# A change to a kernel

A Trainium2 kernel in Tile. Each change is traced through the code before it is run; then its result is given, and at the end why.

## The inputs

From the reference program:

~~~python
kernel_name = 'mk_xattn_seq_d1_seqx_r4_95ed9b'
~~~

The reference program's inputs, by name, type and shape:

~~~text
x: float32 [4, 512, 512]
ctx_2048: float32 [4, 512, 512]
mask_BxS2_bf1: bool [4, 512]
L0_xattn_ln1_w: float32 [512]
L0_xattn_ln1_b: float32 [512]
L0_xattn_q_w: float32 [512, 512]
L0_xattn_q_b: float32 [512]
L0_xattn_k_w: float32 [512, 512]
L0_xattn_k_b: float32 [512]
L0_xattn_v_w: float32 [512, 512]
L0_xattn_v_b: float32 [512]
L0_xattn_cproj_w: float32 [512, 512]
L0_xattn_cproj_b: float32 [512]
L0_xattn_ln2_w: float32 [512]
L0_xattn_ln2_b: float32 [512]
L0_xattn_fc_w: float32 [512, 2048]
L0_xattn_fc_b: float32 [2048]
L0_xattn_proj_w: float32 [2048, 512]
L0_xattn_proj_b: float32 [512]
~~~

## The kernel

This version passes the check below.

~~~python
from contextlib import ExitStack
import numpy as np
import concourse.bass as bass
import concourse.tile as tile
from concourse import mybir
from concourse.bass import ts
from concourse.masks import make_identity
from concourse._compat import with_exitstack
F32 = mybir.dt.float32
U8 = mybir.dt.uint8
AF = mybir.ActivationFunctionType
ALU = mybir.AluOpType
PSUM = bass.MemoryType.PSUM
FMAX = float(np.finfo(np.float32).max)
EPS = 1e-5
P = 128
B, L, D, H = 4, 512, 512, 16
HD = D // H
INNER = 4 * D
NT = L // P
ND = D // P
NG = ND
HG = H // NG
NF = INNER // P
NQ = 4
FQ = NF // NQ
NI = P // HD
NW = B * NG
SPLIT = 1
FIRST = 2
IN_G = (1, 3, 5, 7)
IN_XE = (25, 27, 29, 31)
BY_ROW = ((1, 1), (1, 3))
BY_ACT = ((1, 2),)
NORM_ACT = BY_ACT + ((2, 0), (2, 1))
MW = 8
WARM = 9
PW = 2 * NT * HG * HD
LN1W, LN1B, QB, KB, LN2W, LN2B, FCB = 0, 4, 8, 12, 16, 20, 24
NVEC = 24 + NF
@with_exitstack
def xattn_block(ctx: ExitStack, tc: tile.TileContext, x, rawT, encT, mask, q_w, k_w, v_w, c_w, fc_w, p_w, vecs, rows, out):
    nc = tc.nc
    scale = float(np.float32(1.0) / np.sqrt(HD).astype(np.float32))
    def pools(stack, **bufs):
        return [stack.enter_context(tc.tile_pool(name=n, bufs=k)) for n, k in bufs.items()]
    const, keep, hids, tiles, small = pools(ctx, const=1, keep=1, hids=4, tiles=4, small=4)
    dram = ctx.enter_context(tc.tile_pool(name="dram", bufs=1, space=bass.MemoryType.DRAM))
    att = ctx.enter_context(ExitStack())
    one, two, five = pools(att, one=1, two=2, five=5)
    banks = [ctx.enter_context(tc.tile_pool(name=n, bufs=4, space=PSUM)) for n in ("ps_acc", "ps_last")]
    ctx.enter_context(tc.manual_schedule())
    ident = const.tile([P, P], F32, tag="ident", name="ident")
    vec = const.tile([P, NVEC], F32, tag="vec", name="vec")
    row = const.tile([P, 3, D], F32, tag="row", name="row")
    m8 = one.tile([P, L], U8, tag="m8", name="m8")
    nhalf = const.tile([P, NT], F32, tag="nhalf", name="nhalf")
    rn, rnT = (const.tile([P, HD], F32, tag=n, name=n) for n in ("rn", "rnT"))
    qb = const.tile([P, NG], F32, tag="qb", name="qb")
    wc = one.tile([P, ND, D], F32, tag="wc", name="wc")
    xe = one.tile([P, NI * (PW + 2 * HD)], F32, tag="xe", name="xe")
    gt = const.tile([P, NI * (PW + 2 * HD)], F32, tag="gt", name="gt")
    eT, xT = (xe[:, i * ND * L : (i + 1) * ND * L].rearrange("p (d l) -> p d l", d=ND) for i in range(2))
    gT = [gt[:, i * FQ * L : (i + 1) * FQ * L].rearrange("p (k l) -> p k l", k=FQ) for i in range(2)]
    pbt = const.tile([P, NF * D], F32, tag="pbt", name="pbt")
    ptt = const.tile([P, 3 * (NF // 2) * (D // 2)], F32, tag="ptt", name="ptt")
    pb = pbt.rearrange("p (c i n) -> p c i n", c=NF // 2, i=2)
    pt = ptt.rearrange("p (s c n) -> p s c n", s=3, c=NF // 2)
    ys = const.tile([P, 3, 2, L // 2], F32, tag="ys", name="ys")
    wsum = const.tile([P, 2, 3, 2, P], F32, tag="wsum", name="wsum")
    def k_q(w, i):
        n = w % 4 * 2 + i
        return pbt[:, n * D : (n + 1) * D]
    def mlp_w(n):
        n = n % MW + MW
        return pbt[:, n * D : (n + 1) * D]
    def score_tile():
        n = count[2] % 6
        count[2] += 1
        n = n // 2 * 4 + n % 2
        return ptt[:, n * D : (n + 1) * D]
    def score_pair():
        n = (count[2] - 1) % 6 // 2 * 4
        return ptt[:, n * D : (n + 2) * D]
    def kqv_w(w, i):
        n = 4 * i + 2 + w % 2
        return ptt[:, n * D : (n + 1) * D].rearrange("p (d f) -> p d f", d=ND)
    S = {"gelu": []}
    count = [0, 0, 0, 0, 0, 0]
    Q = [nc.sync]
    def acc_tile(name):
        n = count[5]
        count[5] += len(banks) > 1
        return banks[n // 4 % len(banks)].tile([P, D], F32, tag="acc", name=name)
    def ln_stat(key, t, src):
        if t == 0:
            S["mv", key] = small.tile([P, NT, 2], F32, tag="mv", name=f"mv{key[0]}_{key[1]}")
        st = small.tile([P, 6], F32, tag="st", name=f"st{key[0]}_{key[1]}_{t}")
        nc.vector.bn_stats(st, src)
        nc.vector.bn_aggr(S["mv", key][:, t, :], st)
    def ln_rs(key):
        ve = small.tile([P, NT], F32, tag="ve", name=f"ve{key[0]}_{key[1]}")
        nc.gpsimd.tensor_scalar(ve, S["mv", key][:, :, 1], EPS, 1.0, ALU.add, ALU.mult)
        if key in BY_ROW:
            rs, nm = rn[:, :NT], rn[:, NT : 2 * NT]
            nc.gpsimd.tensor_tensor(rs, ve, nhalf, ALU.pow)
            nc.gpsimd.tensor_tensor(nm, S["mv", key][:, :, 0], rs, ALU.mult)
            nc.gpsimd.tensor_scalar(nm, nm, -1.0, 0.0, ALU.mult, ALU.add)
            return
        rs = small.tile([P, NT], F32, tag="rs", name=f"rs{key[0]}_{key[1]}")
        nc.gpsimd.tensor_tensor(rs, ve, nhalf, ALU.pow)
        S["rs", key] = rs
        if key in NORM_ACT:
            nm = small.tile([P, NT], F32, tag="nm", name=f"nm{key[0]}_{key[1]}")
            nc.gpsimd.tensor_tensor(nm, S["mv", key][:, :, 0], rs, ALU.mult)
            nc.gpsimd.tensor_scalar(nm, nm, -1.0, 0.0, ALU.mult, ALU.add)
            S["nm", key] = nm
    def ln_norm(key, t, dst, src):
        if key in NORM_ACT and (key, t) != ((2, 0), 3):
            nc.scalar.activation(
                dst, src, AF.Identity, bias=S["nm", key][:, t : t + 1], scale=S["rs", key][:, t : t + 1]
            )
            return
        nc.vector.tensor_scalar(
            dst, src, S["mv", key][:, t, 0:1], S["rs", key][:, t : t + 1], ALU.subtract, ALU.mult
        )
    def ln_turn(key, d, xn, dst):
        w, bi = (LN1W, LN1B) if key[0] == 1 else (LN2W, LN2B)
        tp = acc_tile(f"tp{key[0]}_{key[1]}_{d}")
        for t in range(NT):
            nc.tensor.transpose(tp[:, ts(t, P)], xn[t][:, ts(d, P)], ident)
        wd, bd = vec[:, w + d : w + d + 1], vec[:, bi + d : bi + d + 1]
        if d in (1, 2) and key not in BY_ACT:
            nc.vector.tensor_scalar(dst[:, d, :], tp, wd, bd, ALU.mult, ALU.add)
        else:
            nc.scalar.activation(dst[:, d, :], tp, AF.Identity, bias=bd, scale=wd)
    def queue(b):
        return Q[0] if b else nc.sync
    def load_enc(b):
        for d in range(ND):
            queue(b).dma_start(out=eT[:, d, :], in_=encT[b, ts(d, P), :])
    def load_x(b):
        S["xn", b] = [tiles.tile([P, D], F32, tag="xn", name=f"xn1_{b}_{t}") for t in range(NT)]
        for t in range(NT):
            queue(b).dma_start(out=S["xn", b][t], in_=x[b, ts(t, P), :])
    def ln1(b, part):
        xn = S["xn", b]
        for t in range(NT):
            if part == 2:
                ln_norm((1, b), t, xn[t], xn[t])
            elif t // 2 == part:
                ln_stat((1, b), t, xn[t])
        if part == 1:
            ln_rs((1, b))
    def load_raw(b):
        S["xn", b] = [tiles.tile([P, L], F32, tag="xn", name=f"raw_{b}_{d}") for d in range(ND)]
        for d in range(ND):
            nc.sync.dma_start(out=S["xn", b][d], in_=rawT[b, ts(d, P), :])
    def store_rn(b):
        nc.vector.transpose(rnT, rn)
        d = S["rn", b] = dram.tile([2, L], F32, tag=f"rn{b}", name=f"rn{b}")
        for i in range(NI):
            nc.sync.dma_start(
                out=d.rearrange("a (t i q) -> i (a t) q", i=NI, q=HD)[i], in_=rnT[i * HD : i * HD + 2 * NT, :]
            )
    def load_rn(b):
        S["rows", b] = [hids.tile([P, L], F32, tag="hid2", bufs=2, name=f"rn_{b}_{i}") for i in range(2)]
        for i in range(2):
            nc.sync.dma_start(out=S["rows", b][i], in_=S["rn", b][i : i + 1, :].broadcast_to([P, L]))
    def ln1_rows(b, *ds):
        for d in ds:
            for i, op in enumerate((ALU.mult, ALU.add)):
                nc.gpsimd.tensor_tensor(S["xn", b][d], S["xn", b][d], S["rows", b][i], op)
    def ln1_affine(b):
        for d in range(ND):
            nc.scalar.activation(
                xT[:, d, :], S["xn", b][d], AF.Identity,
                bias=vec[:, LN1B + d : LN1B + d + 1], scale=vec[:, LN1W + d : LN1W + d + 1],
            )
    def ln1_turn(b, d):
        ln_turn((1, b), d, S["xn", b], xT)
    def load_mask(b, queue):
        queue.dma_start(out=m8, in_=mask[b : b + 1, :].broadcast_to([P, L]))
    def make_mb(b):
        mb = one.tile([P, L], F32, tag="mb", name=f"mb_{b}")
        nc.vector.tensor_scalar(mb, m8, 0.0, FMAX, ALU.is_equal, ALU.mult)
        if b + 1 < B:
            load_mask(b + 1, nc.gpsimd)
        S["mb", b] = mb
    def load_w(w, queue=None, names=("wk", "wq", "wv")):
        if w >= NW:
            return
        g = w % NG
        for i, (n, src) in enumerate((("wk", k_w), ("wq", q_w), ("wv", v_w))):
            if n in names:
                S[n, w] = kqv_w(w, i)
                (queue or Q[0]).dma_start(out=S[n, w], in_=src[:, g, :, :])
    def prep_k(w):
        b, g = divmod(w, NG)
        kT = k_q(w, 0)
        acc = acc_tile(f"acck_{w}")
        for d in range(ND):
            nc.tensor.matmul(acc, S["wk", w][:, d, :], eT[:, d, :], start=(d == 0), stop=(d == ND - 1))
        load_w(w + 2, names=("wk",))
        nc.scalar.activation(kT, acc, AF.Identity, bias=vec[:, KB + g : KB + g + 1], scale=1.0)
        S["kT", w] = kT
    def prep_q(w):
        b, g = divmod(w, NG)
        qT = k_q(w, 1)
        parts = [slice(0, L)] if w else [slice(0, 2 * P), slice(2 * P, L)]
        for c in parts:
            acc = acc_tile(f"accq_{w}_{c.start}")[:, c]
            for d in range(ND):
                nc.tensor.matmul(acc, S["wq", w][:, d, :], xT[:, d, c], start=(d == 0), stop=(d == ND - 1))
            nc.scalar.activation(qT[:, c], acc, AF.Identity, bias=qb[:, g : g + 1], scale=-scale)
        load_w(w + 2, names=("wq",))
        S["qT", w] = qT
    def prep_v(w):
        b = w // NG
        v = five.tile([P, NT, P], F32, tag="v", name=f"v_{w}")
        acc = acc_tile(f"accv_{w}")
        for t in range(NT):
            for d in range(ND):
                nc.tensor.matmul(
                    acc[:, ts(t, P)], eT[:, d, ts(t, P)], S["wv", w][:, d, :],
                    start=(d == 0), stop=(d == ND - 1),
                )
        load_w(w + 2, names=("wv",))
        nc.scalar.copy(v, acc.rearrange("p (t f) -> p t f", t=NT))
        S["v", w] = v
        if w:
            v_bias(w)
    def v_bias(w):
        v, bias = S["v", w], row[:, 2, ts(w % NG, P)]
        nc.gpsimd.tensor_tensor(v, v, bias[:, None, :].broadcast_to([P, NT, P]), ALU.add)
    def scores(w, qt):
        qT, kT = S["qT", w], S["kT", w]
        S["sc", w, qt] = [acc_tile(f"sc_{w}_{qt}_{h}") for h in range(HG)]
        for h in range(HG):
            r = slice(h * HD, (h + 1) * HD)
            nc.tensor.matmul(S["sc", w, qt][h], qT[r, ts(qt, P)], kT[r, :], start=True, stop=True)
    def soften(w, qt, *heads):
        for h in heads:
            s = score_tile()
            mn = small.tile([P, 1], F32, tag="mn", bufs=2 * HG, name=f"mn_{w}_{qt}_{h}")
            nc.vector.tensor_tensor_reduce(
                out=s, in0=S["sc", w, qt][h], in1=S["mb", w // NG], scale=1.0, scalar=FMAX,
                op0=ALU.add, op1=ALU.min, accum_out=mn,
            )
            nc.scalar.activation(s, s, AF.Exp, bias=mn, scale=-1.0, accum_out=S["sums", w][:, qt, h : h + 1])
            if h % 2:
                S["ps", w, qt, h // 2] = score_pair()
    def turn(w, qt, k):
        tb = S["tb", w, qt // 2]
        tv = tb[:, :, :PW].rearrange("p j (a t h q) -> p a h t j q", a=2, t=NT, h=HG)
        nc.vector.transpose(tv[:, qt % 2, 2 * k : 2 * k + 2], S["ps", w, qt, k])
    def block(w, half, fill, pairs, mid):
        q0, q1 = 2 * half, 2 * half + 1
        if half == 0:
            S["sums", w] = small.tile([P, NT, HG], F32, tag="sums", name=f"sums_{w}")
        tb = S["tb", w, half] = two.tile([P, NI, PW + 2 * HD], F32, tag="tb", name=f"tb_{w}_{half}")
        scores(w, q0)
        scores(w, q1)
        soften(w, q0, 0, 1, 2, 3)
        run(mid)
        soften(w, q1, 0, 1)
        turn(w, q0, 0)
        turn(w, q0, 1)
        soften(w, q1, 2, 3)
        fill(0)
        turn(w, q1, 0)
        rs = small.tile([P, 2, HG], F32, tag="rsum", name=f"rsum_{w}_{half}")
        nc.vector.reciprocal(rs, S["sums", w][:, 2 * half : 2 * half + 2, :])
        rr = one.tile([P, 2, HG, HD], F32, tag="rr", name=f"rr_{w}_{half}")
        nc.scalar.copy(rr, rs[:, :, :, None].broadcast_to([P, 2, HG, HD]))
        if not pairs:
            gelus()
        turn(w, q1, 1)
        nc.vector.transpose(
            tb[:, :, PW:].rearrange("p j (a q) -> p a j q", a=2), rr.rearrange("p a h d -> p (a h d)")
        )
        waiting.append((w, half))
        last = w == NW - 1 and half
        if last:
            exchange()
        fill(1)
        if not last:
            exchange()
        fill(2)
    waiting, held = [], {}
    def target(w, half):
        pair = 2 * w + half
        return "gt" if pair in IN_G else "xe" if pair in IN_XE else "pT"
    def exchange():
        while waiting and target(*waiting[0]) not in held:
            w, half = waiting.pop(0)
            held[target(w, half)] = w, half
            copies(w, half)
    def copies(w, half):
        tb, to = S["tb", w, half], target(w, half)
        if to == "pT":
            pT = one.tile([P, NI, PW + 2 * HD], F32, tag="pT", name=f"pT_{w}_{half}")
        else:
            pT = (gt if to == "gt" else xe).rearrange("p (i n) -> p i n", i=NI)
        for i in range(NI):
            nc.gpsimd.tensor_copy(pT[ts(i, HD), i], tb[ts(i, HD), i])
        for d in range(1, NI):
            for i in (0, 2, 1, 3):
                j = (i + d) % NI
                nc.sync.dma_start(out=pT[ts(j, HD), i], in_=tb[ts(i, HD), j])
        S["pT", w, half] = pT
    def attend(w, half):
        b, g = divmod(w, NG)
        if g == 0 and half == 0:
            S["oT", b] = one.tile([P, NG, L], F32, tag="oT", name=f"oT_{b}")
        v, pT = S["v", w], S["pT", w, half]
        av = acc_tile(f"av_{w}_{half}")
        o = S["oT", b][:, g, ts(half, 2 * P)]
        shape, kw = "p (a i q) -> p a i q", dict(a=2, i=NI)
        pv = pT[:, :, :PW].rearrange("p i (a t h q) -> p t h a i q", a=2, t=NT, h=HG)
        p = [[pv[:, t, h] for h in range(HG)] for t in range(NT)]
        r = pT[:, :, PW:].rearrange("p i (a q) -> p a i q", a=2)
        for t in range(NT):
            for h in range(HG):
                nc.tensor.matmul(
                    av[ts(h, HD), : 2 * P].rearrange(shape, **kw), v[:, t, ts(h, HD)], p[t][h],
                    start=(t == 0), stop=(t == NT - 1),
                )
        o, a = o.rearrange(shape, **kw), av[:, : 2 * P].rearrange(shape, **kw)
        nc.vector.tensor_tensor(o, a, r, ALU.mult)
        del held[target(w, half)]
        exchange()
    def add_row(h, i):
        nc.gpsimd.tensor_tensor(h, h, row[:, i, :], ALU.add)
    def stays(b, t):
        return b == 0 or b == SPLIT and t < 2
    def load_h(b, *ts_):
        if ("xa", b) not in S:
            S["xa", b] = dram.tile([L, D], F32, tag=f"xa{b}", name=f"xa{b}")
        for t in ts_:
            if b == B - 1:
                S["h", b, t] = k_q(t // 2, t % 2)
            else:
                pool, tag, n = (tiles, "xn", 4) if not stays(b, t) else (hids, "hid2", 2) if b else (hids, "hid", 4)
                S["h", b, t] = pool.tile([P, D], F32, tag=tag, bufs=n, name=f"h_{b}_{t}")
            Q[0].dma_start(out=S["h", b, t], in_=x[b, ts(t, P), :])
            if stays(b, t):
                S["hid", b, t] = S["h", b, t]
    def c_bias(b):
        for t in range(NT):
            add_row(S["h", b, t], 0)
    def cproj(b, t):
        h = S["h", b, t]
        acc = acc_tile(f"accc_{b}_{t}")
        for g in range(NG):
            nc.tensor.matmul(acc, S["oT", b][:, g, ts(t, P)], wc[:, g, :], start=(g == 0), stop=(g == NG - 1))
        nc.vector.tensor_tensor(h, acc, h, ALU.add)
        if not stays(b, t):
            (nc.sync if b == B - 1 else nc.gpsimd).dma_start(out=S["xa", b][ts(t, P), :], in_=h)
    def load_xn(b):
        for t in range(NT):
            S["h", b, t] = tiles.tile([P, D], F32, tag="xn", name=f"hn_{b}_{t}")
            Q[0].dma_start(out=S["h", b, t], in_=S["xa", b][ts(t, P), :])
    def load_hid(b, ts_):
        for t in ts_:
            if ("hid", b, t) not in S:
                S["hid", b, t] = hids.tile([P, D], F32, tag="hid", name=f"hid_{b}_{t}")
            Q[0].dma_start(out=S["hid", b, t], in_=S["xa", b][ts(t, P), :])
        for t in ts_:
            add_row(S["hid", b, t], 1)
    def stat2(b, t):
        ln_stat((2, b), t, S["h", b, t])
    def norm2(b, t):
        h = S["h", b, t]
        y = tiles.tile([P, D], F32, tag="xn", name=f"xn2_{b}_{t}") if stays(b, t) else h
        S.setdefault(("yn", b), {})[t] = y
        ln_norm((2, b), t, y, h)
    def proj_bias(b):
        for t in range(NT):
            if stays(b, t):
                add_row(S["hid", b, t], 1)
    def ln2_turn(b, d):
        if d == 0:
            S["yT", b] = keep.tile([P, ND, L], F32, tag="yT", name=f"yT_{b}")
        ln_turn((2, b), d, S["yn", b], S["yT", b])
    def fcs(b, *cs):
        return [("fc", b, c) for c in cs]
    def pjs(b, q, *ts_):
        return [("p", b, q, t) for t in ts_ or range(NT)]
    products = fcs(0, 0, 1, 2, 3) + pjs(0, 0) + fcs(0, 4, 5) + pjs(0, 1) + fcs(0, 6, 7) + pjs(0, 2)
    products += fcs(SPLIT, 0) + pjs(0, 3) + fcs(SPLIT, 1, 2, 3) + pjs(SPLIT, 0) + pjs(SPLIT, 1)
    last_use, done = {}, 0
    for name, b, i, *_ in products:
        n = 2 if name == "fc" else FQ
        done += 2 if name == "fc" else 1
        last_use |= {(name, b, f): done - 1 for f in range(i * n, (i + 1) * n)}
    weights = [(*k, n) for k, n in last_use.items()]
    weights += [("p", SPLIT, FIRST * FQ + k, None) for k in range(MW)]
    def load_mlp():
        while count[0] < len(weights) and (count[0] < MW or weights[count[0] - MW][3] < count[1]):
            name, b, f, _ = weights[count[0]]
            w = mlp_w(count[0])
            if name == "fc":
                w = w.rearrange("p (d f) -> p d f", d=ND)
            Q[0].dma_start(out=w, in_=fc_w[:, f, :, :] if name == "fc" else p_w[ts(f, P), :])
            S[name + "w", b, f] = w
            count[0] += 1
    NP = NF // 2
    HL = L // 2
    def sub(o, x0, x1, engine=None):
        (engine or nc.vector).tensor_tensor(o, x0, x1, ALU.subtract)
    def add(engine, o, x0, x1):
        engine.tensor_tensor(o, x0, x1, ALU.add)
    def a_sums(a11, a12, a21, a22, s1, s2, s3, s4, engine=None):
        add(engine or nc.vector, s1, a21, a22)
        sub(s3, a11, a21, engine)
        sub(s2, s1, a11, engine)
        sub(s4, a12, s2, engine)
    def b_sums(b11, b12, b21, b22, t1, t2, t3, t4):
        sub(t1, b12, b11)
        sub(t2, b22, t1)
        sub(t3, b22, b12)
        sub(t4, b21, t2)
    def y_blocks(b):
        return [S["yT", b][:, 2 * k : 2 * k + 2, j * HL : (j + 1) * HL] for k in range(2) for j in range(2)]
    def y_sums(b):
        y11, y12, y21, y22 = y_blocks(b)
        e = nc.gpsimd if b == SPLIT else nc.vector
        sub(ys[:, 0], y12, y11)
        sub(ys[:, 1], y22, ys[:, 0])
        sub(y12, y22, y12, e)
        sub(ys[:, 2], y21, ys[:, 1], e)
    def acc_half(name):
        return acc_tile(name).rearrange("p (i l) -> p i l", i=2)
    def gelus(q=None):
        for item in list(S["gelu"]):
            if q in (None, item[0]):
                S["gelu"].remove(item)
                item[1]()
    def fc_seven(b, c, g, a, s, half, q=None):
        y11, t3, y21, y22 = y_blocks(b)
        t1, t2, t4 = (ys[:, i] for i in range(3))
        s1, s2, s3, s4 = s
        q1, q26 = (acc_half(f"{n}_{b}_{c}") for n in ("q1", "q26"))
        q57, q34 = (half(f"{n}_{b}_{c}") for n in ("q57", "q34"))
        p1 = small.tile([P, HL], F32, tag="p1", bufs=1, name=f"p1_{b}_{c}")
        g = g.rearrange("p i (j l) -> p (i j) l", j=2)
        def product(o, x, y):
            for k in range(2):
                nc.tensor.matmul(o, x[:, k], y[:, k], start=(k == 0), stop=(k == 1))
        product(q1[:, 0], a[0][:, 0:2], y11)
        nc.scalar.copy(p1, q1[:, 0])
        gelus()
        product(q26[:, 0], a[0][:, 2:4], y21)
        product(q26[:, 1], s2, t2)
        add(nc.vector, g[:, 0:4:3], q26, p1[:, None, :].broadcast_to([P, 2, HL]))
        product(q57[:, 1], s3, t3)
        product(q57[:, 0], s1, t1)
        u2 = g[:, 3:4]
        add(nc.vector, g[:, 1:3], q57, u2.broadcast_to([P, 2, HL]))
        add(nc.vector, g[:, 3], q57[:, 0], g[:, 2])
        product(q34[:, 0], s4, y22)
        product(q34[:, 1], a[1][:, 2:4], t4)
        add(nc.vector, g[:, 1:3], q34, g[:, 1:3])
        def gelu():
            for i in range(2):
                f = 2 * c + i
                h = g[:, 2 * i : 2 * i + 2]
                nc.scalar.activation(h, h, AF.Gelu_apprx_tanh, bias=vec[:, FCB + f : FCB + f + 1], scale=1.0)
        S["gelu"].append((q, gelu))
        if q is None:
            gelus()
    sums_dram = dram.tile([NP, P, 4, 2, P], F32, tag="ws", name="ws")
    fc_pairs = [(0, c) for c in range(NP)] + [(SPLIT, c) for c in range(FIRST * FQ // 2)]
    def raw_pair(b, c):
        return [S["fcw", b, 2 * c + i] for i in range(2)]
    def fc_sums():
        while count[3] < len(fc_pairs) and count[3] < count[4] + 2:
            b, c = fc_pairs[count[3]]
            if ("fcw", b, 2 * c + 1) not in S:
                return
            x, y = raw_pair(b, c)
            s = wsum[:, count[3] % 2]
            a_sums(x[:, :2], x[:, 2:], y[:, :2], y[:, 2:], s[:, 0], s[:, 1], y[:, :2], s[:, 2], nc.gpsimd)
            if b == 0:
                nc.gpsimd.dma_start(out=sums_dram[c, :, :3], in_=s)
                nc.gpsimd.dma_start(out=sums_dram[c, :, 3], in_=y[:, :2])
            S["ws", b, c] = s[:, 0], s[:, 1], y[:, :2], s[:, 2]
            count[3] += 1
    def fc_by_pair(b, c):
        q, k = divmod(2 * c, FQ)
        fc_seven(b, c, gT[q % 2][:, k : k + 2, :], raw_pair(b, c), S["ws", b, c], acc_half, q % 2)
        count[1] += 2
        count[4] += 1
        load_mlp()
        fc_sums()
    def proj(b, q, t):
        gelus(q % 2)
        acc = acc_tile(f"accp_{b}_{q}_{t}")
        for k in range(FQ):
            nc.tensor.matmul(
                acc, gT[q % 2][:, k, ts(t, P)], S["pw", b, q * FQ + k], start=(k == 0), stop=(k == FQ - 1)
            )
        h = S["hid", b, t]
        nc.vector.tensor_tensor(h, acc, h, ALU.add)
        if q == NQ - 1:
            (nc.gpsimd if b == 0 else nc.sync).dma_start(out=out[b, ts(t, P), :], in_=h)
        count[1] += 1
        load_mlp()
        fc_sums()
    wa = [gt[:, i * 2048 : i * 2048 + 1024].rearrange("p (i d f) -> p i d f", i=2, d=ND) for i in range(2)]
    ws = [gt[:, i * 2048 + 1024 : i * 2048 + 2048].rearrange("p (i k f) -> p i k f", i=4, k=2) for i in range(2)]
    def load_wa(c):
        nc.sync.dma_start(out=wa[c % 2][:, 0], in_=fc_w[:, 2 * c, :, :])
        nc.sync.dma_start(out=wa[c % 2][:, 1, 2:], in_=fc_w[:, 2 * c + 1, 2:, :])
        nc.sync.dma_start(out=ws[c % 2], in_=sums_dram[c])
    def p_sums(c):
        c = slice(c, c + 2)
        b11, b12, b21, b22 = (pb[:, c, k, j * HL : (j + 1) * HL] for k in range(2) for j in range(2))
        b_sums(b11, b12, b21, b22, pt[:, 0, c], pt[:, 1, c], b12, pt[:, 2, c])
    def last_mlps():
        last, = pools(ctx, last=1)
        ps_last = banks.pop()
        assert count[5] % 8 < 4
        count[5] = 0
        ga = last.tile([P, NP, 2, L], F32, tag="ga", name="ga")
        gs = last.tile([P, 3, NP, HL], F32, tag="gs", name="gs")
        hl = last.tile([P, NT, D], F32, tag="hl", name="hl")
        for t in range(NT):
            S["hid", SPLIT + 1, t] = hl[:, t]
        p1p, u2p, u3p = (last.tile([P, 2, HL], F32, tag=n, name=n) for n in ("p1p", "u2p", "u3p"))
        p1s = last.tile([P, 2, P], F32, tag="p1s", name="p1s")
        tt = last.tile([P, 4, 3, NP // 2, P], F32, tag="tt", name="tt")
        w_more = wsum.rearrange("p a s k f -> p (a s k) f")
        x_more = [
            gt[:, n : n + NP // 2 * P].rearrange("p (c n) -> p c n", c=NP // 2) for n in (1024, 1536, 3072)
        ]
        def more(i):
            return [w_more[:, 4 * n : 4 * n + 4] if i == 4 else tt[:, i, n] for n in range(3)]
        def quarters(m):
            return [m[:, i * NP // 2 : (i + 1) * NP // 2, ts(j, P)] for i in range(2) for j in range(2)]
        def w_sums(i, w):
            w11, w12, w21, w22 = quarters(w)
            t1, t2, t4 = more(i)
            return [lambda o=o, x=x, y=y: sub(o, x, y) for o, x, y in (
                (t1, w12, w11), (t2, w22, t1), (w12, w22, w12), (t4, w21, t2)
            )]
        def x_sums(x, free):
            x11, x21, x12, x22 = quarters(x)
            s1, s2, s4 = free if isinstance(free, list) else quarters(free)[:3]
            add(nc.vector, s1, x21, x22)
            sub(s2, s1, x11)
            sub(x21, x11, x21)
            sub(s4, x12, s2, nc.gpsimd)
        def forty_nine(b, name, o, x, w, free, i):
            x11, s3, x12, x22 = quarters(x)
            s1, s2, s4 = free if isinstance(free, list) else quarters(free)[:3]
            w11, t3, w21, w22 = quarters(w)
            t1, t2, t4 = more(i)
            r1, r26 = (acc_tile(f"{n}{name}_{b}").rearrange("p (i n) -> p i n", i=4) for n in ("r1", "r26"))
            r57, r34 = (
                half_tile(f"{n}{name}_{b}").rearrange("p i (j n) -> p (i j) n", j=2) for n in ("r57", "r34")
            )
            o = o.rearrange("p t (j n) -> p (t j) n", j=2)
            p1 = p1s[:, i % 2]
            def product(r, x, w):
                for c in range(NP // 2):
                    nc.tensor.matmul(r, x[:, c], w[:, c], start=(c == 0), stop=(c == NP // 2 - 1))
            product(r1[:, 0], x11, w11)
            nc.scalar.copy(p1, r1[:, 0])
            product(r26[:, 0], x12, w21)
            product(r26[:, 1], s2, t2)
            add(nc.vector, o[:, 0:4:3], r26[:, :2], p1[:, None, :].broadcast_to([P, 2, P]))
            product(r57[:, 1], s3, t3)
            product(r57[:, 0], s1, t1)
            add(nc.vector, o[:, 1:3], r57[:, :2], o[:, 3:4].broadcast_to([P, 2, P]))
            add(nc.vector, o[:, 3], r57[:, 0], o[:, 2])
            product(r34[:, 0], s4, w22)
            product(r34[:, 1], x22, t4)
            add(nc.vector, o[:, 1:3], r34[:, :2], o[:, 1:3])
        def half_tile(name):
            return ps_last.tile([P, D], F32, tag="acc", name=name).rearrange("p (i l) -> p i l", i=2)
        def g_sums(c):
            c = slice(c, c + 2)
            a11, a12, a21, a22 = (ga[:, c, k, j * HL : (j + 1) * HL] for j in range(2) for k in range(2))
            a_sums(a11, a12, a21, a22, gs[:, 0, c], gs[:, 1, c], a21, gs[:, 2, c])
        def fc_pair(b, c):
            fc_seven(b, c, ga[:, c], [wa[c % 2][:, i] for i in range(2)],
                     [ws[c % 2][:, i] for i in (0, 1, 3, 2)], half_tile)
        def project(b, pairs, sums, turns, middle):
            g11, g12, g21, g22 = (ga[:, :, k, j * HL : (j + 1) * HL] for j in range(2) for k in range(2))
            b11, b12, b21, b22 = (pb[:, :, k, j * HL : (j + 1) * HL] for k in range(2) for j in range(2))
            t1, t2, t3, t4 = pt[:, 0], pt[:, 1], b12, pt[:, 2]
            s1, s2, s3, s4 = gs[:, 0], gs[:, 1], g21, gs[:, 2]
            def product(o, a, w, ts_=range(2)):
                for t in ts_:
                    for c in pairs:
                        nc.tensor.matmul(
                            o[:, t], a[:, c, ts(t, P)], w[:, c], start=(c == pairs[0]), stop=(c == pairs[-1])
                        )
            def hid(i, j, t):
                return S["hid", b, 2 * i + t][:, j * HL : (j + 1) * HL]
            def join(engine, i, j, src):
                for t in range(2):
                    add(engine, hid(i, j, t), src[:, t], hid(i, j, t))
            def store(i, j):
                for t in range(2):
                    nc.sync.dma_start(out=out[b, ts(2 * i + t, P), j * HL : (j + 1) * HL], in_=hid(i, j, t))
            q1 = acc_half(f"q1p_{b}")
            steps = [(t, c) for c_ in (pairs[:-1], pairs[-1:]) for t in range(2) for c in c_]
            for n, (t, c) in enumerate(steps):
                nc.tensor.matmul(
                    q1[:, t], g11[:, c, ts(t, P)], b11[:, c],
                    start=n == 0, stop=c == pairs[-1], skip_group_check=t > 0,
                )
            nc.scalar.copy(p1p, q1)
            sums()
            if b > SPLIT:
                x_sums(g12, x_more)
                x_sums(s4, g11)
                forty_nine(b, "2", u3p, g12, b21, x_more, 4)
                if b < B - 1:
                    load_wa(0)
                    load_wa(1)
                turns()
                join(nc.gpsimd, 0, 0, p1p)
                join(nc.gpsimd, 0, 0, u3p)
                store(0, 0)
                x_sums(s2, g12)
                forty_nine(b, "3", u3p, s4, b22, g11, 0)
                join(nc.gpsimd, 0, 1, u3p)
                split(2)
                x_sums(s3, s4)
                forty_nine(b, "6", u2p, s2, t2, g12, 1)
                add(nc.vector, u2p, u2p, p1p)
                x_sums(s1, s2)
                split(4)
                forty_nine(b, "7", u3p, s3, t3, s4, 2)
                add(nc.vector, u3p, u3p, u2p)
                for i, j, src in ((0, 1, u2p), (1, 0, u3p), (1, 1, u3p)):
                    join(nc.gpsimd, i, j, src)
                forty_nine(b, "5", p1p, s1, t1, s2, 3)
                join(nc.vector, 0, 1, p1p)
                join(nc.vector, 1, 1, p1p)
            else:
                q2 = acc_half(f"q2p_{b}")
                product(q2, g12, b21)
                turns()
                q3 = half_tile(f"q3p_{b}")
                product(q3, s4, b22)
                join(nc.vector, 0, 0, q2)
                join(nc.gpsimd, 0, 0, p1p)
                store(0, 0)
                q6 = acc_half(f"q6p_{b}")
                product(q6, s2, t2)
                add(nc.vector, u2p, q6, p1p)
                join(nc.vector, 0, 1, q3)
                q7 = half_tile(f"q7p_{b}")
                product(q7, s3, t3)
                add(nc.vector, u3p, q7, u2p)
                for i, j, src in ((0, 1, u2p), (1, 0, u3p), (1, 1, u3p)):
                    join(nc.gpsimd, i, j, src)
                q5 = half_tile(f"q5p_{b}")
                product(q5, s1, t1)
                join(nc.vector, 0, 1, q5)
                join(nc.vector, 1, 1, q5)
            store(0, 1)
            store(1, 1)
            middle()
            q4 = half_tile(f"q4p_{b}"), acc_half(f"q4p_{b}")
            for t in range(2):
                product(q4[t], g22, t4, (t,))
                add(nc.vector, hid(1, 0, t), q4[t][:, t], hid(1, 0, t))
                nc.sync.dma_start(out=out[b, ts(2 + t, P), :HL], in_=hid(1, 0, t))
        half = FIRST * FQ // 2
        to_split = (
            w_sums(4, pb[:, :, 1, :HL]) + w_sums(0, pb[:, :, 1, HL:]) + w_sums(1, pt[:, 1])
            + w_sums(2, pb[:, :, 0, HL:]) + w_sums(3, pt[:, 0])
        )
        def split(n):
            for _ in range(min(n, len(to_split))):
                to_split.pop(0)()
        for b, pairs, new in (
            (SPLIT, range(half, NP), range(half)), (SPLIT + 1, range(NP), ()), (SPLIT + 2, range(NP), ())
        ):
            for c in pairs:
                split(2 if b == B - 2 and c < NP - 1 else 0)
                fc_pair(b, c)
                if c + 2 < NP:
                    load_wa(c + 2)
                elif b == SPLIT:
                    load_wa(c + 2 - NP)
                if new:
                    n = (c - half + 2) % half
                    for i in range(2):
                        nc.sync.dma_start(out=pb[:, n, i, :], in_=p_w[ts(2 * n + i, P), :])
                if c % 2 == 0 and c != pairs[0]:
                    g_sums(c - 2)
                if (b, c) == (B - 1, half - 1):
                    load_hid(b, range(NT))
                if b == B - 3 and c < NP - 1:
                    stat2(B - 1, c - pairs[0])
                if b == B - 2:
                    if c == 0:
                        stat2(b + 1, NT - 1)
                        ln_rs((2, b + 1))
                    for t in {4: (0,), 5: (1, 2), 7: (3,)}.get(c, ()):
                        norm2(b + 1, t)
            g_sums(NP - 2)
            def sums(b=b, new=new):
                for c in new[::2]:
                    p_sums(c)
                if new:
                    load_hid(b + 1, range(NT))
            def turns(b=b):
                if b + 1 < B:
                    run(turns2(b + 1))
                if b == SPLIT:
                    load_xn(B - 1)
            def middle(b=b):
                if b + 1 < B:
                    y_sums(b + 1)
            project(b, pairs, sums, turns, middle)
    CHAIN, TURN = 3.4, 0.5
    def do(fn):
        return [(0.0, fn)]
    def next_(fn):
        return [(0.01, fn)]
    def A(w):
        if w >= NW:
            return []
        return [
            (CHAIN, lambda: prep_k(w)),
            (CHAIN, lambda: prep_q(w)),
            (CHAIN, lambda: prep_v(w)),
        ]
    def C(b):
        return [(CHAIN, lambda t=t: cproj(b, t)) for t in range(NT)]
    def turns1(b):
        return [(TURN, lambda d=d: ln1_turn(b, d)) for d in range(ND)]
    def turns2(b):
        return [(TURN, lambda d=d: ln2_turn(b, d)) for d in range(ND)]
    def inputs(b):
        ln = [(0.0, lambda part=part: ln1(b, part)) for part in range(3)]
        return do(lambda: load_x(b)), ln, turns1(b), do(lambda: load_enc(b))
    def run(work, budget=None):
        spent = 0.0
        while work and (budget is None or spent + work[0][0] / 2 <= budget):
            cost, fn = work.pop(0)
            fn()
            spent += cost
        return spent
    load_w(0, nc.sync, ("wk",))
    nc.scalar.dma_start(out=vec, in_=vecs)
    make_identity(nc, ident)
    nc.gpsimd.memset(nhalf, -0.5)
    nc.gpsimd.memset(rn, 0.0)
    load_enc(0)
    load_w(0, nc.sync, ("wv",))
    load_x(0)
    load_w(1, nc.sync, ("wk",))
    load_w(0, nc.sync, ("wq",))
    warm = acc_tile("warm")
    for _ in range(WARM):
        nc.tensor.matmul(warm[:, :P], ident, ident, start=True, stop=True)
    nc.sync.dma_start(out=row, in_=rows[None, :, :].broadcast_to([P, 3, D]))
    load_mask(0, nc.sync)
    load_w(1, nc.sync, ("wv", "wq"))
    for t in range(NT):
        nc.sync.dma_start(out=gt[:, ts(t, D)], in_=x[1, ts(t, P), :])
    for part in range(3):
        ln1(0, part)
    prep_k(0)
    prep_v(0)
    prep_k(1)
    run(turns1(0))
    load_raw(1)
    load_h(0, *range(NT))
    nc.sync.dma_start(out=wc, in_=c_w)
    load_mlp()
    make_mb(0)
    nc.vector.tensor_scalar(qb, vec[:, QB : QB + NG], 0.0, -scale, ALU.add, ALU.mult)
    for t in range(NT):
        ln_stat((1, 1), t, gt[:, ts(t, D)])
    ln_rs((1, 1))
    prep_q(0)
    v_bias(0)
    mlp = [
        (2 * CHAIN * 7 / 8, lambda i=i: fc_by_pair(*i)) if name == "fc" else (CHAIN, lambda i=i: proj(*i))
        for name, *i in products
    ]
    def some(n):
        taken = []
        while n > 0:
            n -= 1 if mlp[0][0] == CHAIN else 2
            taken.append(mlp.pop(0))
        assert n == 0
        return taken
    def hid_(b, *ts_):
        return do(lambda: load_hid(b, ts_))
    def h_(b, *ts_):
        return do(lambda: load_h(b, *ts_))
    def cb(b):
        return do(lambda: c_bias(b))
    def pb_(b):
        return do(lambda: proj_bias(b))
    def rs(b):
        return do(lambda: ln_rs((2, b)))
    def stat(b, *ts_):
        return do(lambda: [stat2(b, t) for t in ts_])
    def norm(b, *ts_):
        return do(lambda: [norm2(b, t) for t in ts_])
    ahead, mids, fills = {}, {}, {}
    def put(p, *work, before=(), mid=()):
        work = [item for part in work for item in part]
        ahead[p], mids[p] = list(before), list(mid)
        fills[p] = work
    k2, q2, v2 = A(2)
    k3, q3, v3 = A(3)
    k4, q4, v4 = A(4)
    k5, q5, v5 = A(5)
    k6, q6, v6 = A(6)
    put(0, [(CHAIN, lambda: prep_v(1)), v2], do(lambda: store_rn(1)), [k2])
    put(1, [k3, (0.0, lambda: prep_q(1)), (CHAIN, lambda: (prep_v(3), load_enc(1), load_rn(1)))])
    put(2, [q2], [k4], do(lambda: ln1_rows(1, 0, 1)))
    put(3, [q3, v4], do(lambda: ln1_rows(1, 2, 3)))
    put(4, [k5, v5], do(lambda: ln1_affine(1)))
    put(5, [q4, q5])
    put(6, [k6, q6])
    x1, x2, x3, x4 = inputs(2)
    k, q, v = A(7)
    c, t2 = C(0), turns2(0)
    put(7, [v6, k], cb(0))
    put(8, x1, [q, v], x4)
    put(9, c[:1], do(lambda: attend(3, 1)), x2[:2], c[1:2], x2[2:], stat(0, 0), c[2:3], stat(0, 1),
        c[3:], stat(0, 2), x3, stat(0, 3), rs(0))
    k, q, v = A(8)
    put(10, [k], norm(0, 0, 1), [v], norm(0, 2, 3), do(fc_sums), [q], t2)
    k, q, v = A(9)
    put(11, [k, v], some(2), pb_(0), mid=do(lambda: y_sums(0)))
    x1, x2, x3, x4 = inputs(3)
    put(12, [q], some(2), x1)
    k, q, v = A(10)
    put(13, [k], x2[:1], some(2), [v], x2[1:2], do(lambda: load_raw(3)))
    put(14, do(lambda: store_rn(3)), [q], do(lambda: load_rn(3)), some(2))
    put(15, some(4))
    k, q, v = A(11)
    put(16, do(lambda: ln1_rows(3, *range(ND))), [k, q], some(2))
    put(17, h_(1, 0, 1), [v], next_(lambda: ln1_affine(3)), h_(1, 2, 3), x4, cb(1), C(1))
    k, q, v = A(12)
    put(18, [q], some(2), [k])
    put(19, some(2), [v])
    k, q, v = A(13)
    put(20, [k, q], stat(1, 0, 1, 2, 3), rs(1), some(2))
    put(21, [v], some(2))
    k, q, v = A(14)
    t2 = turns2(1)
    put(22, [k, q], norm(1, 0, 1), some(2), norm(1, 2, 3))
    put(23, some(1), [v], t2, pb_(1), some(1), h_(2, 2, 3, 0, 1))
    k, q, v = A(15)
    c = C(2)
    put(24, [k, q], cb(2), [v], do(lambda: y_sums(SPLIT)))
    put(25, c[:3])
    put(26, c[3:], do(lambda: attend(12, 0)), some(2))
    put(27, some(3))
    put(28, some(3))
    put(29, some(4))
    put(30, some(3), hid_(1, 2, 3))
    put(31, some(3))
    due = {p: (p - 2,) for p in range(10, 2 * NW)}
    due |= {p: (p - 3,) for p in range(3, 9)} | {9: (6,), 26: ()}
    for p in range(2 * NW):
        w, half = divmod(p, 2)
        if half == 0 and w and w % NG == 0:
            make_mb(w // NG)
        run(ahead[p])
        for pair in due.get(p, ()):
            attend(*divmod(pair, 2))
        def fill(n, work=fills[p]):
            if n or not work or work[0][0] <= CHAIN:
                run(work, CHAIN if n < 2 else None)
        block(w, half, fill, any(cost > CHAIN for cost, _ in fills[p]), mids[p])
    gelus()
    first_c = FIRST * FQ // 2
    load_h(B - 1, *range(NT))
    run(stat(2, 0, 1))
    attend(NW - 1, 0)
    run(some(2) + stat(2, 2, 3) + rs(2) + cb(B - 1) + norm(2, 0, 1) + some(2))
    load_wa(first_c)
    attend(NW - 1, 1)
    run(mlp + norm(2, 2, 3))
    p_sums(first_c)
    load_wa(first_c + 1)
    c = C(B - 1)
    run(c[:2])
    p_sums(first_c + 2)
    run(c[2:])
    att.close()
    last_mlps()
def kernel(**inputs):
    import concourse.bacc as bacc
    from concourse.bass_utils import run_bass_kernel_spmd
    a = {k.replace("L0_xattn_", ""): np.ascontiguousarray(v) for k, v in inputs.items()}
    def chunks(v):
        return v.reshape(-1, P).T
    def by_partition(w):
        return np.ascontiguousarray(w.reshape(-1, P, w.shape[1]).transpose(1, 0, 2))
    def by_chunk(w):
        return np.ascontiguousarray(w.reshape(-1, P, w.shape[1] // P, P).transpose(1, 2, 0, 3))
    arrays = {
        "x": a["x"],
        "rawT": np.ascontiguousarray(a["x"].transpose(0, 2, 1)),
        "encT": np.ascontiguousarray(a["ctx_2048"].transpose(0, 2, 1)),
        "mask": a["mask_BxS2_bf1"].view(np.uint8),
        "q_w": by_chunk(a["q_w"]),
        "k_w": by_chunk(a["k_w"]),
        "v_w": by_chunk(a["v_w"]),
        "c_w": by_partition(a["cproj_w"]),
        "fc_w": by_chunk(a["fc_w"]),
        "p_w": a["proj_w"],
        "vecs": np.ascontiguousarray(
            np.concatenate([chunks(a[n]) for n in ("ln1_w", "ln1_b", "q_b", "k_b", "ln2_w", "ln2_b", "fc_b")], axis=1)
        ),
        "rows": np.stack([a["cproj_b"], a["proj_b"], a["v_b"]]),
    }
    arrays = {f"{n}_dram": v for n, v in arrays.items()}
    nc = bacc.Bacc("TRN2", target_bir_lowering=False, num_devices=1, dynamic_dma_scratch_size=4096)
    args = [
        nc.dram_tensor(n, v.shape, mybir.dt.from_np(v.dtype), kind="ExternalInput").ap() for n, v in arrays.items()
    ]
    args.append(nc.dram_tensor("out_dram", (B, L, D), F32, kind="ExternalOutput").ap())
    with tile.TileContext(nc) as tc:
        xattn_block(tc, *args)
    r = run_bass_kernel_spmd(nc, [arrays], core_ids=[0])
    return r.results[0]["out_dram"]
~~~

## The check

Each version is built for the chip and then run in the instruction-level simulator with its race detector on. The run must end, and the outputs must be finite and agree with the reference within bounds. A version can fail by a data race, a semaphore race, a deadlock, NaN or inf, wrong values, a read of memory that it has not written, or a refusal by the build. The simulator fills memory that was never written with NaN and refuses most reads of bytes that still belong to an earlier tile. Tile gives a tile its slot at its first write; tiles of one tag take their slots in the order in which the code first writes them, while other ready work may be reordered; a deadlock over slots is found when the kernel is built.

## Change 1, to the kernel above

~~~diff
--- before.py
+++ after.py
@@ -230,6 +230,24 @@
         S["v", w] = v
         if w:
             v_bias(w)
+    def prep_v_pair(w):
+        pair = range(w, w + 2)
+        for u in pair:
+            S["v", u] = five.tile([P, NT, P], F32, tag="v", name=f"v_{u}")
+        n = 10
+        wv = ptt[:, n * D : (n + 2) * D].rearrange("p (g d f) -> p d g f", g=2, d=ND)
+        for i in range(2):
+            acc = acc_tile(f"accv_{w}_{i}").rearrange("p (t g f) -> p t g f", t=2, g=2)
+            for t in range(2):
+                for d in range(ND):
+                    nc.tensor.matmul(
+                        acc[:, t], eT[:, d, ts(2 * i + t, P)], wv[:, d], start=(d == 0), stop=(d == ND - 1)
+                    )
+            for g, u in enumerate(pair):
+                nc.scalar.copy(S["v", u][:, 2 * i : 2 * i + 2], acc[:, :, g])
+        for u in pair:
+            load_w(u + 2, names=("wv",))
+            v_bias(u)
     def v_bias(w):
         v, bias = S["v", w], row[:, 2, ts(w % NG, P)]
         nc.gpsimd.tensor_tensor(v, v, bias[:, None, :].broadcast_to([P, NT, P]), ALU.add)
@@ -734,6 +752,8 @@
             (CHAIN, lambda: prep_q(w)),
             (CHAIN, lambda: prep_v(w)),
         ]
+    def V(w):
+        return [(CHAIN, lambda: prep_v_pair(w))]
     def C(b):
         return [(CHAIN, lambda t=t: cproj(b, t)) for t in range(NT)]
     def turns1(b):
@@ -833,33 +853,34 @@
     put(7, [v6, k], cb(0))
     put(8, x1, [q, v], x4)
     put(9, c[:1], do(lambda: attend(3, 1)), x2[:2], c[1:2], x2[2:], stat(0, 0), c[2:3], stat(0, 1),
-        c[3:], stat(0, 2), x3, stat(0, 3), rs(0))
+        x3)
     k, q, v = A(8)
-    put(10, [k], norm(0, 0, 1), [v], norm(0, 2, 3), do(fc_sums), [q], t2)
+    put(10, c[3:], stat(0, 2, 3), rs(0), [k], norm(0, 0, 1), next_(lambda: [norm2(0, t) for t in (2, 3)]), do(fc_sums), [q], t2)
     k, q, v = A(9)
-    put(11, [k, v], some(2), pb_(0), mid=do(lambda: y_sums(0)))
+    put(11, V(8), [k], some(2), pb_(0), mid=do(lambda: y_sums(0)))
     x1, x2, x3, x4 = inputs(3)
     put(12, [q], some(2), x1)
     k, q, v = A(10)
-    put(13, [k], x2[:1], some(2), [v], x2[1:2], do(lambda: load_raw(3)))
-    put(14, do(lambda: store_rn(3)), [q], do(lambda: load_rn(3)), some(2))
-    put(15, some(4))
+    put(13, [k], some(2))
+    put(14, [q], some(2))
+    put(15, x2[:1], V(10), x2[1:2], do(lambda: load_raw(3)), some(2), do(lambda: store_rn(3)), some(1),
+        do(lambda: load_rn(3)), some(1))
     k, q, v = A(11)
     put(16, do(lambda: ln1_rows(3, *range(ND))), [k, q], some(2))
-    put(17, h_(1, 0, 1), [v], next_(lambda: ln1_affine(3)), h_(1, 2, 3), x4, cb(1), C(1))
+    put(17, h_(1, 0, 1), next_(lambda: ln1_affine(3)), h_(1, 2, 3), x4, cb(1), C(1))
     k, q, v = A(12)
     put(18, [q], some(2), [k])
-    put(19, some(2), [v])
     k, q, v = A(13)
-    put(20, [k, q], stat(1, 0, 1, 2, 3), rs(1), some(2))
-    put(21, [v], some(2))
+    put(19, some(2), [k])
+    put(20, [q], stat(1, 0, 1), some(2))
+    put(21, V(12), stat(1, 2, 3), rs(1), some(2))
     k, q, v = A(14)
     t2 = turns2(1)
     put(22, [k, q], norm(1, 0, 1), some(2), norm(1, 2, 3))
-    put(23, some(1), [v], t2, pb_(1), some(1), h_(2, 2, 3, 0, 1))
-    k, q, v = A(15)
+    k15, q15, _ = A(15)
+    put(23, some(1), [k15], t2, pb_(1), some(1), h_(2, 2, 3, 0, 1))
     c = C(2)
-    put(24, [k, q], cb(2), [v], do(lambda: y_sums(SPLIT)))
+    put(24, [q15], cb(2), V(14), do(lambda: y_sums(SPLIT)))
     put(25, c[:3])
     put(26, c[3:], do(lambda: attend(12, 0)), some(2))
     put(27, some(3))
~~~

### Trace

1. Hunks in order.
 - New `prep_v_pair(w)`: two "v" tiles (pool `five`, bufs=5), two PSUM acc tiles, a view of `ptt` slots 10 and 11, loads of `wv` for w+2 and w+3, two `v_bias` calls.
 - New `V(w)`: one work item of cost CHAIN.
 - `put(9)`/`put(10)`: `c[3:]` (that is `cproj(0, 3)`), `stat(0, 2)`, `stat(0, 3)` and `rs(0)` leave fill 9 for fill 10; v8 goes; norms 2 and 3 become one `next_` item.
 - `put(11)`: `V(8)`. `put(13..15)`: v10 and v11 become `V(10)` in fill 15, with `ln1` parts, `load_raw(3)`, `store_rn(3)` and `load_rn(3)` moved there.
 - `put(17..21)`: v11 removed, k13 to 19, `V(12)` to 21, stats split. `put(23)`/`put(24)`: k15 to 23, `V(14)` to 24.

2. Weight view. `kqv_w` gives n = 4*i + 2 + w%2, and `wv` has i=2, so even w is slot 10 and odd w slot 11. `n = 10` with `"p (g d f) -> p d g f"`, g=2, d=4, f=128 covers 2*512 columns: g=0 is w and g=1 is w+1. Score tiles use n//2*4+n%2 for n=0..5, giving 0, 1, 4, 5, 8, 9, so there is no overlap. `wv[:, d]` has 2*128 = 256 moving columns in two runs, a legal operand. Who fills them for V(8)? `prep_v(6)` (fill 7) loads wv 8 and `prep_v(7)` (fill 8) loads wv 9. Each pair afterwards loads w+2 and w+3, and `load_w` returns at 16. All come before the first read.

3. PSUM in `prep_v_pair`. `acc` is [128, 2, 2, 128], 512 fp32 values or one bank. `acc[:, t]` is 256 columns. Does the second group's start harm the first? The Trainium skill's PSUM page says a first matmul clears bits over the bank, not data. Group t=0 has ended at d=3 before t=1 starts, so its sums stay. The copies take `acc[:, :, g]`, [P, 2, 128], into `S["v", u][:, 2*i : 2*i+2]`; i=0 fills t 0, 1 and i=1 fills t 2, 3. All four are written before `v_bias`. This closes.

4. Slots of "v", bufs=5. v8 takes v3's slot: v3 ends with `attend(3, 1)` in fill 9. v9 takes v4's slot: v4 ends with pair 9, due at p=11 before block 11. v10 and v11 (fill 15) need v5 and v6, pairs 11 and 13, due at 13 and 15. v12 and v13 (fill 21) need v7 and v8, pairs 15 and 17, due at 17 and 19. v14 and v15 (fill 24) need v9 and v10, pairs 19 and 21, due at 21 and 23. Every releasing read precedes the new write. Reads: v8 is first used by pair 16 at p=18, v10 by pair 20 at 22, v12 in fill 26, v14 by pair 28 at 30. All are later than the writes.

5. `eT` and `xT`. V(8) and V(10) (fills 11 and 15) read batch 2's encoder, loaded in fill 8 and replaced by `x4` in fill 17. k11 and q11 are in fill 16. V(12) and V(14) read batch 3's. Pair 25 puts `pT` into `xe` in block 25, after V(14) and q15 in fill 24. This closes.

6. `some(n)` counts. fc 0..3 of batch 0 are taken in fills 11 to 14, two units each. Fill 15 takes `some(2)`, `some(1)`, `some(1)` from the four products of `pjs(0, 0)`, each one unit. The later totals per fill match: 16, 18, 19, 20 and 21 take 2 each. The assertion `n == 0` holds.

7. `cproj(0, 3)` in fill 10. It reads `S["oT", b][:, g, ts(t, P)]` with b=0, t=3. The tile is `one.tile([P, NG, L], F32, tag="oT", ...)`; pool `one` has one buffer, so oT_0 and oT_1 share a single slot. When is oT_1 first written? In `attend(4, 0)`, where w=4 gives g=0, half=0: `nc.vector.tensor_tensor(o, a, r, ALU.mult)`. That is pair 8.

8. When is pair 8 attended? `due = {p: (p - 2,) for p in range(10, 2 * NW)}` gives due[10] = (8,). The main loop does `run(ahead[p])`, then `attend(*divmod(pair, 2))` for due pairs, then `block(w, half, fill, ...)`. ahead[10] is empty, as `before=()`. Fill 10 runs inside `block`, after the softens. So the code writes oT_1 first and reads oT_0 in `cproj(0, 3)` afterwards. Before the change `c[3:]` was in fill 9, wholly before that attend.

9. Is this stale data or a wait? oT_0's release depends on all its accessors, `cproj(0, 3)` among them, so the vector multiply into oT_1 waits for that matmul. Nothing lets oT_1 overwrite it, hence no race.

10. Can `cproj(0, 3)` run without that multiply? It needs an "acc" PSUM tile. Code order from `attend(4, 0)`: av_4_0, then eight score tiles sc_5_0_* and sc_5_1_*, then accc_0_3. The two pools hold 4+4 = 8 banks, and `acc_tile` walks them four at a time. The ninth tile after av_4_0 needs banks freed by av_4_0's reader (the blocked multiply) or by the `tensor_tensor_reduce` reads in `soften`. Those reads are on the vector engine, behind the blocked multiply in code order. The kernel enters `tc.manual_schedule()`, whose name indicates the written order is kept, and the Trainium skill's PSUM page states that the VectorE queue is strict FIFO. The cycle is: oT_1 multiply waits for `cproj(0, 3)`; that waits for a PSUM bank; the bank waits for softens; the softens sit behind the multiply.

11. Could reordering rescue it? Only if later vector work could pass the multiply, against the manual order. The neighbouring lines fit the cycle: C(1) is in fill 17, before pair 16's attend at p=18; and `26: ()` with `put(26, c[3:], do(lambda: attend(12, 0)), ...)` holds the first attend of batch 3 back until batch 2's last `cproj`. No such exception covers p=10: due[10] stays (8,).

12. Remaining moves. `stat2(0, 2)`, `stat2(0, 3)` and `ln_rs((2, 0))` come after `cproj(0, 3)` and before the norms in fill 10, so names exist. `load_raw(3)` follows the `ln1` statistics of batch 3, and `store_rn(3)` follows `ln_rs((1, 3))` in `ln1(3, 1)`. `load_rn(3)` follows the store, and `ln1_rows` is in fill 16. No fault there.

13. Weighing. The paired V product is sound in view, banks and slots. The fault is the delayed `cproj(0, 3)`: a read of the single-slot oT_0 placed after the first write of oT_1, with the vector queue blocked between. The forecast is a deadlock over the slot, found when the kernel is built.

Verdict before the run: it deadlocks (chance of passing: 4 in 100).

### Result

The version deadlocked.

~~~text
DeadlockException: Deadlock detected!
Tile pT_4_1_1461 (needed by I-1462, InstTensorCopy from kernel.py::324) is waiting for a slot of tag 'pT' of pool 'one' (bufs=1); all of that tag's slots are held by pT_4_0_1284.
Tile oT_1_1442 (needed by I-1460, InstTensorTensor from kernel.py::348) is waiting for a slot of tag 'oT' of pool 'one' (bufs=1); all of that tag's slots are held by oT_0_588.
Tile sc_5_1_3_1491 (needed by I-1495, InstMatmult from kernel.py::259) is waiting for a slot of tag 'acc' of pool 'ps_last' (bufs=4); all of that tag's slots are held by av_4_0_1443, sc_5_0_0_1480, sc_5_0_1_1481, sc_5_1_2_1490.
If the tiles on a line above must be live at the same time, raise bufs= for their tag or give some of them another tag.
  line 953, in kernel: with tile.TileContext(nc) as tc:
~~~

## Trying a fix

Steps 7 to 10 found it. The second line's oT_1_1442, first written by I-1460 in `attend(4, 0)`, needs the slot of oT_0_588, which `cproj(0, 3)` still has to read. The third line's held banks close the cycle. The read must precede that attend.

~~~diff
--- before.py
+++ after.py
@@ -856,5 +856,6 @@
         x3)
     k, q, v = A(8)
-    put(10, c[3:], stat(0, 2, 3), rs(0), [k], norm(0, 0, 1), next_(lambda: [norm2(0, t) for t in (2, 3)]), do(fc_sums), [q], t2)
+    put(10, stat(0, 2, 3), rs(0), [k], norm(0, 0, 1), next_(lambda: [norm2(0, t) for t in (2, 3)]), do(fc_sums), [q], t2,
+        before=c[3:])
     k, q, v = A(9)
     put(11, V(8), [k], some(2), pb_(0), mid=do(lambda: y_sums(0)))
~~~

`run(ahead[p])` precedes the due attends, so `cproj(0, 3)` reads oT_0 before oT_1 is written; its input is complete after `attend(3, 1)` in fill 9. The count of acc tiles stays the same. C(1) and C(2) already precede the next batch's first attend. Fill 10's budget now takes k8 earlier, after the last reads of kT 4. The remaining risk is a second fault among the moved V, `ln1` and `load_rn` items that the deadlock hid. Chance of passing: 86 in 100.

The patched version passed the check.

The run confirms that reading oT_0 before `attend(4, 0)` clears the deadlock, and no hidden fault showed. The patched version was not run on a chip. The patch cures the fault and keeps every `V` item. It gives up placing `cproj(0, 3)` inside block 10. Untested alternatives are `c[3:]` back in `put(9)`, or `10: ()` in `due` with `attend(4, 0)` after `c[3:]` in fill 10, as at 26.

## Why change 1 failed

With one buffer, every accessor of a tile must be able to run before the first write of the next tile of its tag. That rule follows from Tile's slot handling. Before the change `c[3:]` stood in `put(9)`, so batch 0's last read of its `oT` tile came before p=10, where the main loop attends the next batch's first pair ahead of `block`.

On a chip. The build stops while the instructions are being ordered, so no program exists and nothing reaches a chip.

The trace in hindsight. Steps 7 to 10 decided it: the single `oT` slot, `due[10]`, and the scores ahead of `cproj(0, 3)`.

Step 10 puts the shortage one tile late: "The ninth tile after av_4_0 needs banks". The eight banks hold `av_4_0` and seven scores, so the eighth tile after `av_4_0`, `sc_5_1_3`, is already short, and `accc_0_3` is never reached. So the bank wait in the cycle belongs to `sc_5_1_3`, with `cproj(0, 3)` behind it on the tensor engine; the rest of the cycle stands.

Step 10's in-order premise leaned partly on the name `tc.manual_schedule()`. The deadlock agrees with it.

The trace named no second fault. The patched version keeps `V(8)`, `V(10)`, `V(12)` and `V(14)` and passes, which bears out steps 2 to 6 for all four calls.

To carry over. When a change moves a last reader of a single-buffer tile to a later fill, check which due `attend` first writes the next tile of that tag, and whether the reader waits, through data, a slot or an engine's queue, on that write or on work queued behind it; here the link was a bank for `sc_5_1_3`.
